# Semaphore offsets and redundant waits across the grid preparation, expert-weight split, residual load and output store

A Trainium2 kernel in raw Bass, reviewed for correctness before it was run.

## The reference

~~~python
import numpy as np
import jax
import jax.numpy as jnp
def _softmax(x, axis=-1):
    return jax.nn.softmax(x, axis=axis)
def _gelu(x):
    return jax.nn.gelu(x, approximate=True)
def _silu(x):
    return jax.nn.silu(x)
def _sigmoid(x):
    return jax.nn.sigmoid(x)
def _layernorm(x, axis=-1, eps=1e-05):
    m = jnp.mean(x, axis=axis, keepdims=True)
    v = jnp.var(x, axis=axis, keepdims=True)
    return (x - m) / jnp.sqrt(v + eps)
def _scatter_add(tgt, idx, src, axis=0):
    return tgt.at[idx].add(src)
def _segment_sum(src, seg, n):
    return jax.ops.segment_sum(src, seg, n)
kernel_name = 'mk_adaln_ffn_d2_seqx_r4_fa6ca3'
def setup_inputs(seed: int=0):
    np.random.seed(seed)
    _w = jnp.asarray
    def _rec_inputs():
        import jax
        import jax.numpy as jnp
        _rk = jax.random.key(seed)
        x = -1.394e-06 + 0.9999 * jax.random.normal(jax.random.fold_in(_rk, 1), (4, 512, 512), jnp.float32)
        _lenS = 512 - jax.random.randint(jax.random.fold_in(_rk, 7), (4,), 0, max(1, 512 // 4) + 1, jnp.int32)
        _lenS2 = 512 - jax.random.randint(jax.random.fold_in(_rk, 8), (4,), 0, max(1, 512 // 4) + 1, jnp.int32)
        cond_2048 = -0.00499425 + 1.0058 * jax.random.normal(jax.random.fold_in(_rk, 11), (4, 512), jnp.float32)
        return (x, cond_2048)
    x, cond_2048 = _rec_inputs()
    def _L0_cond_setup():
        import jax, jax.numpy as jnp
        import numpy as np
        B, T, D = (16, 128, 512)
        key = jax.random.key(seed)
        k0, k1, k2, k3 = jax.random.split(key, 4)
        scale = 1.0 / np.sqrt(D)
        return {'initial_state': jax.random.normal(k0, (B, D), jnp.float32), 'inputs': jax.random.normal(k1, (B, T, D), jnp.float32), 'W_ih': jax.random.normal(k2, (D, 3 * D), jnp.float32) * scale, 'W_hh': jax.random.normal(k3, (D, 3 * D), jnp.float32) * scale, 'b_ih': jnp.zeros((3 * D,), jnp.float32), 'b_hh': jnp.zeros((3 * D,), jnp.float32)}
    _L0_cond_all = _L0_cond_setup()
    _L0_cond_in = {k: v for k, v in _L0_cond_all.items() if k in ('W_ih', 'W_hh', 'b_ih', 'b_hh')}
    del _L0_cond_all
    def _L0_ffn_setup():
        import jax, jax.numpy as jnp
        import numpy as np
        NUM_EXPERTS = 8
        RANK = 16
        TOP_K = 2
        SCALING = 32.0 / RANK
        IN_F = 512
        OUT_F = 512
        key = jax.random.key(seed)
        k1, k2, k3, k4, k5 = jax.random.split(key, 5)
        B, T = (4, 512)
        x = jax.random.normal(k1, (B, T, IN_F), dtype=jnp.float32)
        bound_w = 1.0 / np.sqrt(IN_F)
        weight = jax.random.uniform(k2, (OUT_F, IN_F), jnp.float32, -bound_w, bound_w)
        lora_A = jax.random.uniform(k3, (NUM_EXPERTS, RANK, IN_F), jnp.float32, -bound_w, bound_w)
        lora_B = 0.02 * jax.random.normal(k4, (NUM_EXPERTS, OUT_F, RANK), dtype=jnp.float32)
        router_w = jax.random.uniform(k5, (NUM_EXPERTS, IN_F), jnp.float32, -bound_w, bound_w)
        return {'x': x, 'weight': weight, 'lora_A': lora_A, 'lora_B': lora_B, 'router_w': router_w}
    _L0_ffn_all = _L0_ffn_setup()
    _L0_ffn_in = {k: v for k, v in _L0_ffn_all.items() if k in ('weight', 'lora_A', 'lora_B', 'router_w')}
    del _L0_ffn_all
    def _L1_cond_setup():
        import jax, jax.numpy as jnp
        import numpy as np
        N, C, L_IN, L_OUT = (32, 64, 512, 512)
        key = jax.random.key(seed)
        k1, k2 = jax.random.split(key)
        inp = jax.random.normal(k1, (N, C, L_IN), dtype=jnp.float32)
        grid = jax.random.uniform(k2, (N, L_OUT), dtype=jnp.float32) * 2.0 - 1.0
        return {'input': inp, 'grid': grid, 'padding_mode': 1, 'align_corners': 1}
    _L1_cond_all = _L1_cond_setup()
    _L1_cond_in = {k: v for k, v in _L1_cond_all.items() if k in ()}
    del _L1_cond_all
    def _L1_ffn_setup():
        import jax, jax.numpy as jnp
        import numpy as np
        NUM_EXPERTS = 8
        TOP_K = 2
        key = jax.random.key(seed)
        ks = jax.random.split(key, 7)
        B, S, H, I, E = (4, 512, 512, 512, NUM_EXPERTS)
        sc = 0.02
        return {'hidden_states': jax.random.normal(ks[0], (B, S, H), dtype=jnp.float32), 'gate_w': jax.random.normal(ks[1], (E, H), dtype=jnp.float32) * sc, 'gate_b': jax.random.normal(ks[2], (E,), dtype=jnp.float32) * sc, 'w1': jax.random.normal(ks[3], (E, 2 * I, H), dtype=jnp.float32) * sc, 'b1': jax.random.normal(ks[4], (E, 2 * I), dtype=jnp.float32) * sc, 'w2': jax.random.normal(ks[5], (E, H, I), dtype=jnp.float32) * sc, 'b2': jax.random.normal(ks[6], (E, H), dtype=jnp.float32) * sc}
    _L1_ffn_all = _L1_ffn_setup()
    _L1_ffn_in = {k: v for k, v in _L1_ffn_all.items() if k in ('gate_w', 'gate_b', 'w1', 'b1', 'w2', 'b2')}
    del _L1_ffn_all
    return {'x': x, 'cond_2048': cond_2048, 'L0_cond_W_ih': _L0_cond_in['W_ih'], 'L0_cond_W_hh': _L0_cond_in['W_hh'], 'L0_cond_b_ih': _L0_cond_in['b_ih'], 'L0_cond_b_hh': _L0_cond_in['b_hh'], 'L0_ffn_weight': _L0_ffn_in['weight'], 'L0_ffn_lora_A': _L0_ffn_in['lora_A'], 'L0_ffn_lora_B': _L0_ffn_in['lora_B'], 'L0_ffn_router_w': _L0_ffn_in['router_w'], 'L1_ffn_gate_w': _L1_ffn_in['gate_w'], 'L1_ffn_gate_b': _L1_ffn_in['gate_b'], 'L1_ffn_w1': _L1_ffn_in['w1'], 'L1_ffn_b1': _L1_ffn_in['b1'], 'L1_ffn_w2': _L1_ffn_in['w2'], 'L1_ffn_b2': _L1_ffn_in['b2']}
def reference(x, cond_2048, L0_cond_W_ih, L0_cond_W_hh, L0_cond_b_ih, L0_cond_b_hh, L0_ffn_weight, L0_ffn_lora_A, L0_ffn_lora_B, L0_ffn_router_w, L1_ffn_gate_w, L1_ffn_gate_b, L1_ffn_w1, L1_ffn_b1, L1_ffn_w2, L1_ffn_b2):
    import jax
    import jax.numpy as jnp
    def _L0_cond_ref(initial_state, inputs, W_ih, W_hh, b_ih, b_hh):
        import jax, jax.numpy as jnp
        import numpy as np
        B, T, D = (16, 128, 512)
        def cell(h, x):
            gi = x @ W_ih + b_ih
            gh = h @ W_hh + b_hh
            i_r, i_z, i_n = jnp.split(gi, 3, axis=-1)
            h_r, h_z, h_n = jnp.split(gh, 3, axis=-1)
            r = jax.nn.sigmoid(i_r + h_r)
            z = jax.nn.sigmoid(i_z + h_z)
            n = jnp.tanh(i_n + r * h_n)
            h_new = (1.0 - z) * n + z * h
            return (h_new, h_new)
        xs = jnp.swapaxes(inputs, 0, 1)
        _, hs = jax.lax.scan(cell, initial_state, xs)
        return jnp.swapaxes(hs, 0, 1)
    def _L0_ffn_ref(x, weight, lora_A, lora_B, router_w):
        import jax, jax.numpy as jnp
        import numpy as np
        NUM_EXPERTS = 8
        RANK = 16
        TOP_K = 2
        SCALING = 32.0 / RANK
        IN_F = 512
        OUT_F = 512
        B, T, D = x.shape
        N = B * T
        base = jnp.einsum('btd,od->bto', x, weight)
        logits = jnp.einsum('btd,ed->bte', x, router_w)
        probs = jax.nn.softmax(logits, axis=-1)
        topk_vals, topk_idx = jax.lax.top_k(probs, TOP_K)
        topk_vals = topk_vals / topk_vals.sum(axis=-1, keepdims=True)
        w_dense = jnp.zeros((N, NUM_EXPERTS), dtype=x.dtype).at[jnp.arange(N)[:, None], topk_idx.reshape(N, TOP_K)].set(topk_vals.reshape(N, TOP_K))
        x_flat = x.reshape(N, D)
        Ax = jnp.einsum('nd,erd->ner', x_flat, lora_A)
        expert_out = jnp.einsum('ner,ne,eor->no', Ax, w_dense, lora_B) * SCALING
        return base + expert_out.reshape(B, T, OUT_F)
    def _L1_cond_ref(input, grid, padding_mode, align_corners):
        import jax, jax.numpy as jnp
        import numpy as np
        N, C, L_IN, L_OUT = (32, 64, 512, 512)
        L = input.shape[2]
        if align_corners:
            ix = (grid + 1.0) * 0.5 * (L - 1)
        else:
            ix = ((grid + 1.0) * L - 1.0) * 0.5
        x0 = jnp.floor(ix)
        w1 = ix - x0
        w0 = 1.0 - w1
        i0 = x0.astype(jnp.int32)
        i1 = i0 + 1
        i0c = jnp.clip(i0, 0, L - 1)
        i1c = jnp.clip(i1, 0, L - 1)
        v0 = jnp.take_along_axis(input, i0c[:, None, :], axis=2)
        v1 = jnp.take_along_axis(input, i1c[:, None, :], axis=2)
        if padding_mode:
            return w0[:, None, :] * v0 + w1[:, None, :] * v1
        else:
            m0 = ((i0 >= 0) & (i0 < L)).astype(input.dtype)
            m1 = ((i1 >= 0) & (i1 < L)).astype(input.dtype)
            return (w0 * m0)[:, None, :] * v0 + (w1 * m1)[:, None, :] * v1
    def _L1_ffn_ref(hidden_states, gate_w, gate_b, w1, b1, w2, b2):
        import jax, jax.numpy as jnp
        import numpy as np
        NUM_EXPERTS = 8
        TOP_K = 2
        B, S, H = hidden_states.shape
        x = hidden_states.reshape(-1, H)
        logits = x @ gate_w.T + gate_b
        top_vals, top_idx = jax.lax.top_k(logits, TOP_K)
        routing = jax.nn.softmax(top_vals.astype(jnp.float32), axis=-1).astype(x.dtype)
        out = jnp.zeros_like(x)
        E = w1.shape[0]
        for e in range(E):
            h = x @ w1[e].T + b1[e]
            x_glu = h[:, 0::2]
            x_lin = h[:, 1::2]
            y = x_glu * jax.nn.sigmoid(1.702 * x_glu) * (x_lin + 1.0)
            ye = y @ w2[e].T + b2[e]
            we = jnp.sum(routing * (top_idx == e), axis=-1)
            out = out + ye * we[:, None]
        return out.reshape(B, S, H)
    x = x + _L0_ffn_ref(_L0_cond_ref(cond_2048, x, L0_cond_W_ih, L0_cond_W_hh, L0_cond_b_ih, L0_cond_b_hh), L0_ffn_weight, L0_ffn_lora_A, L0_ffn_lora_B, L0_ffn_router_w)
    x = x + _L1_ffn_ref(_L1_cond_ref(x, cond_2048, 1, 1), L1_ffn_gate_w, L1_ffn_gate_b, L1_ffn_w1, L1_ffn_b1, L1_ffn_w2, L1_ffn_b2)
    return x
_drawn_inputs = setup_inputs
def setup_inputs(seed=0):
    import zlib
    import numpy as np
    out = dict(_drawn_inputs(seed))
    spreads = {'L0_cond_b_ih': (0.0, 0.1), 'L0_cond_b_hh': (0.0, 0.305)}
    factors = {'L1_ffn_gate_b': 3.988, 'L1_ffn_b1': 8.0, 'L1_ffn_b2': 4.114}
    for name, (base, spread) in spreads.items():
        noise = np.random.default_rng([zlib.crc32(name.encode()), seed]).standard_normal(out[name].shape)
        drawn = base * np.exp(spread * noise) if base else spread * noise
        out[name] = jnp.asarray(drawn.astype(out[name].dtype))
    for name, factor in factors.items():
        out[name] = (out[name] * factor).astype(out[name].dtype)
    return out
~~~

## The kernel before

This version passed the check below.

Parts that the change does not touch are left out, as marked.

~~~python
import numpy as np
import concourse.bass as bass
from concourse import mybir
from contextlib import ExitStack
F32 = mybir.dt.float32
F16 = mybir.dt.float16
I32 = mybir.dt.int32
U32 = mybir.dt.uint32
ACT = mybir.ActivationFunctionType
ALU = mybir.AluOpType
B, T, D = 4, 512, 512
P = 128
K = D // P
TB = 64
NB = T // TB
N = B * TB
G3 = 3 * K
E = 8
RANK = 16
HALF = (K * 2 * D + K * D) // 2
HEAD = 12
ITERS = 4
STEPS = (TB - HEAD) // ITERS
CHUNK = 512
CONV = 2 * 2 * HALF // CHUNK
TT = N // P
LORA_SCALE = 32.0 / RANK
AS, WS = 16.0, 64.0
PS = AS * WS
YS = AS / (PS * PS)
LEAD = 8
FREE = LEAD - 1
ORDER = [("up", 0), ("up", 1), ("down", 0), ("up", 2), ("down", 1), ("gi", 0), ("up", 3), ("down", 2),
         ("up", 4), ("down", 3), ("gi", 1), ("up", 5), ("down", 4), ("up", 6), ("down", 5), ("up", 7),
         ("down", 6), ("gi", 2), ("down", 7)]
PARTS = ((0, 0), (1, 0), (0, 1))
UP = [(half, k, w, a) for half in range(2) for k in range(K) for w, a in PARTS]
DOWN = [(h, w, a) for h in range(K) for w, a in PARTS]
GI = [(k, w, a) for k in range(K) for w, a in PARTS]
SIZE = {"up": len(UP), "down": len(DOWN), "gi": len(GI)}
# ... lines 41 to 45 left out
def adaln_ffn_kernel(nc, x, h0, grid, w_ih, w_hh, b_ih, b_hh, w_base, lora_a, lora_b, w_router,
                     w_gate, b_gate, w_moe, b1, b2, ident, sel_rank, sel_all, iota_e, iota_f, out):
    scratch = nc.dram_tensor("moe_split", (2 * E, P, 2, HALF), F16).ap()
    ctx = ExitStack()
    with ctx:
        def sb(name, shape, dt):
            return ctx.enter_context(nc.sbuf_tensor(name, shape, dt))
        def pb(name):
            return ctx.enter_context(nc.psum_tensor(name, [P, 512], F32))
        def sem(name):
            return ctx.enter_context(nc.semaphore(name))
# ... lines 57 to 70 left out
        iotf = sb("iotf", [P, 2 * K], F32)
        bi = sb("bi", [P, G3], F32)
        bh = sb("bh", [P, G3], F32)
        bn = sb("bn", [P, K, B], F32)
        b1s = sb("b1s", [P, E, 2, K], F32)
        b1sig = sb("b1sig", [P, E, K], F32)
        b2s = sb("b2s", [E, D], F32)
        gi = sb("gi", [P, G3, B, 2 * TB], F32)
        xc = sb("xc", [P, K, N], F32)
        xs = sb("xs", [P, 2, K, N], F16)
# ... lines 81 to 134 left out
        names = """
            const_in bias_in wih_in whh_in l0_in x_in xres_in grid_in
            setup_dve setup_act weights_split moe_lo moe_hi
            h_ready gates_mm r_pre n_pre z_pre r_done n_done z_done gru_chain h_kept
            x_hi x_split gi_mm gi_done
            hx_copied h_hi h_lo router_mm top_diff top_prob dense_w top_chain wt_mm wt_done
            ax_mm wx_done axw_done ax_hi ax_lo l0_mm x1_done x1_hi x1_lo
            sample_mm sample_done sample_hi sample_lo wb_mm wb_act wb_dve
            up_mm sig_done act_done y_done y_hi y_lo down_mm final_done out_stored
            grid_chain grid_done
        """.split()
        S = {n: sem(n) for n in names}
        stage_in = [sem("stage_in_a"), sem("stage_in_b")]
        stored = [sem("stored_a"), sem("stored_b")]
        w_in = [sem("w_in_a"), sem("w_in_b")]
        passed = {e.engine: sem(f"passed_{n}") for n, e in (("dve", nc.vector), ("pool", nc.gpsimd))}
        block = ctx.enter_context(nc.Block())
        TOP_CHAIN = 11
        GRU_CHAIN = 8
        GRID_CHAIN = 11 + 7 * K
        OPS = GRID_CHAIN // STEPS
        assert OPS * STEPS == GRID_CHAIN
        PAIR = pieces(("up", "down", "gi"))
        PAIR_FFN = pieces(("up", "down"))
        ONLY_GI = pieces(("gi",))
        def apart(engine):
            engine.sem_inc(passed[engine.engine], 1)
        @block.sync
        def _(sp):
            sp.dma_start(wm32[0], w_ih).then_inc(S["wih_in"], 16)
            sp.dma_start(xc[:, :, :], x[0]).then_inc(S["x_in"], 16)
            for dst, src in ((bi[:, :], b_ih), (bh[:, :], b_hh), (h[:, :, :], h0),
                             (b1s[:, :, :, :], b1), (b2s[:, :], b2),
                             (bg16[:, :], b_gate.to_broadcast([P, E]))):
                sp.dma_start(dst, src).then_inc(S["bias_in"], 16)
            sp.dma_start(wm32[1], w_hh).then_inc(S["whh_in"], 16)
            for dst, src in ((st_base, w_base), (st_la, lora_a), (st_lb, lora_b)):
                sp.dma_start(dst, src).then_inc(S["l0_in"], 16)
            for dst, src in ((idt[:, :], ident), (selr[:, :], sel_rank), (sela[:, :, :], sel_all),
                             (iote[:, :], iota_e), (iotf[:, :], iota_f), (wr[:, :, :], w_router),
                             (wg[:, :, :], w_gate)):
                sp.dma_start(dst, src).then_inc(S["const_in"], 16)
            sp.wait_ge(S["x_split"], 1)
            sp.dma_start(xc[:, :, :], x[1]).then_inc(S["x_in"], 16)
            sp.wait_ge(S["weights_split"], 3)
            def load_half(n, par):
                sp.dma_start(wm32[0][:, par * HALF:(par + 1) * HALF],
                             w_moe[bass.ds(n, 1)] if not isinstance(n, int) else w_moe[n:n + 1]
                             ).then_inc(stage_in[par], 16)
            load_half(0, 0)
            load_half(1, 1)
            def pair(it, more):
                for q in range(4):
                    if q == 0:
                        sp.wait_ge(S["grid_chain"], it * GRID_CHAIN)
                        sp.dma_start(g_in, grid[bass.ds(it, 1)].to_broadcast([P, D])
                                     if not isinstance(it, int) else grid[it:it + 1].to_broadcast([P, D])
                                     ).then_inc(S["grid_in"], 16)
                    n = it * 4 + q
                    sp.wait_ge(S["moe_lo"], (it * 4 + (q + 1)) * (HALF // CHUNK))
                    dst = scratch[bass.ds(n, 1)] if not isinstance(n, int) else scratch[n:n + 1]
                    sp.dma_start(dst, wm[:, 1, q % 2]).then_inc(stored[q % 2], 16)
                    if more or q < 2:
                        load_half(it * 4 + (q + 2), q % 2)
            with sp.Fori(0, ITERS - 1) as it:
                pair(it, True)
            pair(ITERS - 1, False)
            for par in range(2):
                sp.wait_ge(stored[par], 16 * E)
            experts = scratch.rearrange("(e h) p l n -> e p h (l n)", h=2)
            def ffn_block(f, x_next):
                if x_next:
                    sp.wait_ge(S["x1_done"], f * 2)
                    sp.dma_start(xc[:, :, :], x[bass.ds((f + 2) % NB, 1)]).then_inc(S["x_in"], 16)
                    sp.wait_ge(S["x_split"], f + 3)
                else:
                    sp.wait_ge(S["x1_done"], f * 2)
                src = x[f:f + 1] if isinstance(f, int) else x[bass.ds(f, 1)]
                sp.dma_start(xc[:, :, :], src).then_inc(S["xres_in"], 16)
                def loads(it):
                    for e in range(2):
                        sp.wait_ge(S["down_mm"], f * 32 + it * 8 + K * (e + 1))
                        sp.dma_start(wm[:, e].rearrange("p h l n -> p h (l n)"),
                                     experts[bass.ds(it * 2 + e, 1)]).then_inc(w_in[e], 16)
                with sp.Fori(0, ITERS) as it:
                    loads(it)
                sp.wait_ge(S["final_done"], f * 2 + 2)
                dst = out[f:f + 1] if isinstance(f, int) else out[bass.ds(f, 1)]
                sp.dma_start(dst, x1[:, :, :]).then_inc(S["out_stored"], 16)
            with sp.Fori(0, NB - 1) as f:
                ffn_block(f, True)
            ffn_block(NB - 1, False)
            sp.wait_ge(S["out_stored"], 16 * NB)
        @block.tensor
        def _(pe):
            mm = nc.tensor.matmul
            def gru(t, wb_f=None):
                pe.wait_ge(S["h_ready"], t + 1)
                for g in (0, 2, 1):
                    if g == 1 and wb_f is not None:
                        pe.wait_ge(S["wb_dve"], wb_f + 1)
                    for j in range(K):
                        col = (g * K + j) * P
                        for k in range(K):
                            for w in range(2):
                                last = mm(pg[g][:, j], whh[:, w, k, col:col + P], hs[:, k],
                                          start=(k == 0 and w == 0), stop=(k == K - 1 and w == 1))
                    last.then_inc(S["gates_mm"], 1)
            def gi_piece(m, bank, done, j):
                k, w, a = GI[j]
                if j == 0 and not (isinstance(done, int) and done <= 0):
                    pe.wait_ge(S["gi_done"], done)
                lhs = wih[:, w, k, m * P:(m + 1) * P] if isinstance(m, int) else wih[:, w, k, bass.ds(m * P, P)]
                i = mm(bank[:, 0:N], lhs, xs[:, a, k], start=(j == 0), stop=(j == len(GI) - 1))
                if j == len(GI) - 1:
                    i.then_inc(S["gi_mm"], 1)
            def up_piece(f, it, i, j):
                half, k, w, a = UP[j]
                e, tile = i // K, i % K
                if j == 0:
                    if tile == 0:
                        pe.wait_ge(w_in[e], (f * ITERS + it + 1) * 16)
                    if i == 0:
                        pe.wait_ge(S["sample_lo"], f + 1)
# ... lines 259 to 264 left out
                if j == len(UP) - 1:
                    r.then_inc(S["up_mm"], 1)
            def down_piece(f, it, i, j):
                hh, w, a = DOWN[j]
                e, tile = i // K, i % K
                if j == 0:
                    pe.wait_ge(S["y_lo"], f * 32 + it * 8 + (i + 1 + LEAD))
                at = K * 2 * D + tile * D + hh * P
                r = mm(bank_acc[hh // 2][:, (hh % 2) * N:(hh % 2 + 1) * N],
                       wm[:, e, at // HALF, w, at % HALF:at % HALF + P], ys[:, i % 2, a],
                       start=False, stop=False, skip_group_check=True)
                if j == len(DOWN) - 1:
                    r.then_inc(S["down_mm"], 1)
            def head(s, f, t):
                if s == 1:
# ... lines 280 to 284 left out
                if s in (3, 10):
                    which = int(s == 10)
                    pe.wait_ge(S["dense_w"], f * 2 + which + 1)
                    for tt in range(TT):
# ... lines 289 to 326 left out
                if s == 11:
# ... lines 328 to 331 left out
                    for e in range(E):
                        if e == 6 and t is not None:
                            pe.wait_ge(S["z_pre"], t + 1)
                        last = mm(p_wb(e), sela[:, e], wt[:, :], start=True, stop=True)
                    last.then_inc(S["wb_mm"], 1)
            def blk(g, gru_on, ffn_on, gi_on):
                f = g - 1
                for s in range(HEAD):
                    if gru_on:
                        gru(g * TB + s)
                    if ffn_on:
                        head(s, f, g * TB + s if gru_on else None)
                slots = PAIR if ffn_on and gi_on else PAIR_FFN if ffn_on else ONLY_GI
                with pe.Fori(0, ITERS) as it:
                    for s in range(STEPS):
                        if gru_on:
                            gru(g * TB + it * STEPS + (HEAD + s), f if ffn_on and s == 0 else None)
                        for kind, i, j in slots[s]:
                            if kind == "gi":
                                if ffn_on and i == 0 and j == 0:
                                    pe.wait_ge(S["wb_dve"], f + 1)
                                gi_piece(it * 3 + i, bank_gi, g * G3 + it * 3 + (i + G3), j)
                            if kind == "up":
                                up_piece(f, it, i, j)
# ... lines 356 to 358 left out
            pe.wait_ge(S["weights_split"], 1)
            for m in range(G3):
                for j in range(len(GI)):
                    gi_piece(m, (bank_gi, bank_acc[0])[m % 2], m - 1, j)
# ... lines 363 to 366 left out
            blk(0, True, False, True)
            pe.wait_ge(S["weights_split"], 4)
            pe.wait_ge(S["grid_done"], 1)
            with pe.Fori(1, NB) as g:
                blk(g, True, True, True)
            blk(NB, False, True, False)
        @block.scalar
        def _(act):
            def run(dst, src, func, **kw):
                return nc.scalar.activation(dst, src, func, **kw)
            def gru_r(t):
                act.wait_ge(S["r_pre"], t + 1)
                run(rg[:, :, :], pre[:, 0], ACT.Sigmoid, scale=1 / PS).then_inc(S["r_done"], 1)
            def gru_nz(t):
                act.wait_ge(S["n_pre"], t + 1)
                run(ng[:, :, :], na[:, :, :], ACT.Tanh, scale=1 / PS).then_inc(S["n_done"], 1)
                act.wait_ge(S["z_pre"], t + 1)
                run(zg[:, :, :], pre[:, 1], ACT.Sigmoid, scale=1 / PS).then_inc(S["z_done"], 1)
            def gi_out(m, bank, chunk, col):
                act.wait_ge(S["gi_mm"], chunk * G3 + (m + 1))
                src = bank[:, 0:N].rearrange("p (b t) -> p b t", t=TB)
                if isinstance(m, int) and isinstance(col, int):
                    dst, bias = gi[:, m, :, col:col + TB], bi[:, m:m + 1]
                else:
                    dst, bias = gi[:, bass.ds(m, 1), :, bass.ds(col, TB)], bi[:, bass.ds(m, 1)]
                run(dst, src, ACT.Identity, bias=bias).then_inc(S["gi_done"], 1)
            def x_hi(chunk):
                act.wait_ge(S["x_in"], (chunk + 1) * 16)
                act.wait_ge(S["gi_mm"], chunk * G3)
                run(xs[:, 0], xc[:, :, :], ACT.Copy, scale=AS).then_inc(S["x_hi"], 1)
            def head_mid(s, f):
                if s == 5:
                    act.wait_ge(S["axw_done"], f + 1)
                    run(axs[:, 0], axw[:, :], ACT.Copy).then_inc(S["ax_hi"], 1)
                if s == 6:
                    act.wait_ge(S["x1_done"], f * 2 + 2)
                    run(x1s[:, 0], x1[:, :, :], ACT.Copy, scale=AS).then_inc(S["x1_hi"], 1)
                if s == 8:
                    act.wait_ge(S["sample_done"], f + 1)
                    run(hxs[:, 0], hx[:, :, :], ACT.Copy).then_inc(S["sample_hi"], 1)
            def head_end(s, f):
                if s == 0:
                    act.wait_ge(S["h_kept"], f * TB + TB)
                    run(hx[:, :, :], hf[:, :, :, :].rearrange("p k b t -> p k (b t)"), ACT.Copy).then_inc(S["hx_copied"], 1)
                    act.wait_ge(S["hx_copied"], f + 1)
                    act.wait_ge(S["up_mm"], f * 32)
                    run(hxs[:, 0], hx[:, :, :], ACT.Copy).then_inc(S["h_hi"], 1)
                if s in (1, 8):
                    which = int(s == 8)
                    act.wait_ge(S["top_diff"], f * 2 + which + 1)
                    run(tpr[:, :, :], tdf[:, :, :], ACT.Sigmoid, scale=1 / AS).then_inc(S["top_prob"], 1)
                if s in (3, 10):
                    which = int(s == 10)
                    act.wait_ge(S["wt_mm"], f * 2 + which + 1)
                    run(wt[:, :], p_wt, ACT.Copy).then_inc(S["wt_done"], 1)
                if s == 4:
                    act.wait_ge(S["ax_mm"], f + 1)
                    run(wx[:, :], bank_acc[0][:, 0:N], ACT.Copy, scale=LORA_SCALE / WS).then_inc(S["wx_done"], 1)
                if s == 7:
                    act.wait_ge(S["sample_mm"], f + 1)
                    for q in range(2):
                        i = run(hx[:, 2 * q:2 * q + 2, :].rearrange("p k n -> p (k n)"), bank_acc[q][:, :], ACT.Copy, scale=1 / WS)
                    i.then_inc(S["sample_done"], 1)
                if s == 11:
                    act.wait_ge(S["wb_mm"], f + 1)
                    for q in range(2):
                        run(wb[:, 2 * q:2 * q + 2, :].rearrange("p k n -> p (k n)"), bank_up[q][:, :], ACT.Copy,
                            scale=YS).then_inc(S["wb_act"], 1)
            def tile_mid(f, it, i):
                act.wait_ge(S["y_done"], f * 32 + it * 8 + (i + 1 + LEAD))
                act.wait_ge(S["down_mm"], f * 32 + it * 8 + (i + FREE))
                run(ys[:, i % 2, 0], lin[:, i % 2], ACT.Copy).then_inc(S["y_hi"], 1)
            def tile_end(f, it, i):
                act.wait_ge(S["up_mm"], f * 32 + it * 8 + (i + 1))
                act.wait_ge(S["y_done"], f * 32 + it * 8 + (i + FREE))
                run(glu[:, i % 2], bank_up[i % 2][:, 0:N], ACT.Sigmoid, scale=1.702 / PS,
                    bias=b1sig[:, bass.ds(it * 2 + i // K, 1), i % K]).then_inc(S["sig_done"], 1)
            def blk(g, gru_on, ffn_on, gi_on):
                f = g - 1
                for s in range(HEAD):
# ... lines 447 to 454 left out
                    if gi_on and s == 2:
                        x_hi(g + 1)
                slots = PAIR if ffn_on and gi_on else PAIR_FFN if ffn_on else ONLY_GI
                ups, gis = ended(slots, "up"), ended(slots, "gi")
                with act.Fori(0, ITERS) as it:
                    for s in range(STEPS):
                        t = g * TB + it * STEPS + (HEAD + s)
                        if gru_on:
                            gru_r(t)
                        if ffn_on and s:
                            for i in ups[s - 1]:
                                tile_mid(f, it, i)
                        if gru_on:
                            gru_nz(t)
                        if ffn_on:
                            for i in ups[s]:
                                tile_end(f, it, i)
                        for q in gis[s]:
                            gi_out(it * 3 + q, bank_gi, g + 1, ((g + 1) % 2) * TB)
                        if not ffn_on:
                            for c in range(CONV):
                                if c * STEPS // CONV == s:
                                    moe_hi(it, c)
                    assert not ups[STEPS - 1]
            def moe_hi(it, c):
                per = HALF // CHUNK
                q = c // per
                if c % per == 0:
                    act.wait_ge(stage_in[q % 2], (it * 2 + (q // 2 + 1)) * 16)
                    act.wait_ge(stored[q % 2], (it * 2 + q // 2) * 16)
                at = (c % per) * CHUNK
                run(wm[:, 1, q % 2, 0, at:at + CHUNK], wm32[0][:, (q % 2) * HALF + at:(q % 2) * HALF + at + CHUNK],
                    ACT.Copy, scale=WS).then_inc(S["moe_hi"], 1)
            act.wait_ge(S["wih_in"], 16)
            wih_f = wih[:, :].rearrange("p l k n -> p l (k n)")
            whh_f = whh[:, :].rearrange("p l k n -> p l (k n)")
            run(wih_f[:, 0], wm32[0], ACT.Copy, scale=WS).then_inc(S["setup_act"], 1)
            x_hi(0)
            act.wait_ge(S["whh_in"], 16)
            run(whh_f[:, 0], wm32[1], ACT.Copy, scale=WS).then_inc(S["setup_act"], 1)
            act.wait_ge(S["bias_in"], 16 * 6)
            run(b2s[:, :], b2s[:, :], ACT.Copy, scale=PS).then_inc(S["setup_act"], 1)
            act.wait_ge(S["l0_in"], 48)
            run(wbase[:, 0].rearrange("p k n -> p (k n)"), st_base, ACT.Copy, scale=WS)
            run(wla[:, 0].rearrange("p k n -> p (k n)"), st_la, ACT.Copy, scale=WS)
            run(wlb[:, 0], st_lb, ACT.Copy, scale=WS).then_inc(S["setup_act"], 1)
            act.wait_ge(S["setup_dve"], 8)
            for m in range(G3):
                gi_out(m, (bank_gi, bank_acc[0])[m % 2], 0, 0)
            blk(0, True, False, True)
            with act.Fori(1, NB) as g:
                blk(g, True, True, True)
            blk(NB, False, True, False)
        @block.vector
        def _(dve):
            V = nc.vector
            tt_, ts_, stt_ = V.tensor_tensor, V.tensor_scalar, V.scalar_tensor_tensor
            def gru(t, base, static=False):
                n = [0]
                def link(i):
                    n[0] += 1
                    i.then_inc(S["gru_chain"], 1)
                    dve.wait_ge(S["gru_chain"], t * GRU_CHAIN + n[0])
                col = bass.ds(base, 1) if not isinstance(base, int) else slice(base, base + 1)
                def gates(g):
                    return gi[:, g * K:(g + 1) * K, :, col]
# ... lines 521 to 534 left out
                dve.wait_ge(S["z_done"], t + 1)
                if not (isinstance(t, int) and t == 0):
                    dve.wait_ge(S["h_kept"], t)
                link(tt_(zd[:, :, :], dh[:, :, :], zg[:, :, :], ALU.mult))
# ... lines 539 to 541 left out
                assert n[0] == GRU_CHAIN, n
            def x_lo(chunk):
                dve.wait_ge(S["x_hi"], chunk + 1)
                stt_(xs[:, 1], xc[:, :, :], AS, xs[:, 0], ALU.mult, ALU.subtract).then_inc(S["x_split"], 1)
            def top_a(which, f):
# ... lines 547 to 553 left out
                if which:
                    link(tt_(lg[:, :, :], p_log, bg16[:, :].unsqueeze(1).to_broadcast([P, TT, E]), ALU.add))
                else:
                    link(V.tensor_copy(lg[:, :, :], p_log))
                for tt in range(TT):
# ... lines 559 to 566 left out
                assert n[0] == 7
            def top_b(which, f):
                n = [7]
                base = (f * 2 + which) * TOP_CHAIN
                def link(i):
                    n[0] += 1
                    i.then_inc(S["top_chain"], 1)
                    dve.wait_ge(S["top_chain"], base + n[0])
                dve.wait_ge(S["top_prob"], f * 2 + which + 1)
                for tt in range(TT):
                    for c in range(2):
                        link(ts_(tw[:, c, tt], iote[:, :], tif[:, tt, c:c + 1], tpr[:, tt, c:c + 1], ALU.is_equal, ALU.mult))
                tt_(tw[:, 2], tw[:, 0], tw[:, 1], ALU.add).then_inc(S["dense_w"], 1)
                assert n[0] == TOP_CHAIN
            def head(s, f):
                if s == 0:
                    dve.wait_ge(S["h_hi"], f + 1)
                    tt_(hxs[:, 1], hx[:, :, :], hxs[:, 0], ALU.subtract).then_inc(S["h_lo"], 1)
                if s in (1, 8):
                    top_a(int(s == 8), f)
                if s in (2, 9):
                    top_b(int(s == 9), f)
                if s == 4:
                    dve.wait_ge(S["wx_done"], f + 1)
                    tt_(axw[:, :], bank_acc[0][:, N:2 * N], wx[:, :], ALU.mult).then_inc(S["axw_done"], 1)
                if s == 5:
                    dve.wait_ge(S["l0_mm"], f + 1)
                    dve.wait_ge(S["xres_in"], f * 16 + 16)
                    dve.wait_ge(S["out_stored"], f * 16)
                    for q in range(2):
                        sl = slice(2 * q, 2 * q + 2)
                        stt_(x1[:, sl, :].rearrange("p k n -> p (k n)"), bank_up[q][:, :], 1 / PS,
                             xc[:, sl, :].rearrange("p k n -> p (k n)"), ALU.mult, ALU.add).then_inc(S["x1_done"], 1)
                if s == 6:
                    dve.wait_ge(S["x1_hi"], f + 1)
                    stt_(x1s[:, 1], x1[:, :, :], AS, x1s[:, 0], ALU.mult, ALU.subtract).then_inc(S["x1_lo"], 1)
                if s == 10:
                    dve.wait_ge(S["sample_hi"], f + 1)
                    tt_(hxs[:, 1], hx[:, :, :], hxs[:, 0], ALU.subtract).then_inc(S["sample_lo"], 1)
                if s == 11:
                    dve.wait_ge(S["wb_mm"], f + 1)
                    ts_(wb[:, 4:6, :].rearrange("p k n -> p (k n)"), bank_gi[:, :], YS, None, ALU.mult)
                    ts_(wb[:, 6:8, :].rearrange("p k n -> p (k n)"), bank_g[1][:, :], YS, None,
                        ALU.mult).then_inc(S["wb_dve"], 1)
            def tile(f, it, i):
                e = it * 2 + i // K
                dve.wait_ge(S["up_mm"], f * 32 + it * 8 + (i + 1))
                dve.wait_ge(S["y_lo"], f * 32 + it * 8 + (i + FREE))
                if i == 0:
                    dve.wait_ge(S["wb_act"], f * 2 + 2)
                    dve.wait_ge(S["wb_dve"], f + 1)
                dve.wait_ge(S["sig_done"], f * 32 + it * 8 + (i + 1))
                stt_(lin[:, i % 2], bank_up[i % 2][:, N:2 * N], b1s[:, bass.ds(e, 1), 1, i % K],
                     wb[:, bass.ds(e, 1)], ALU.add, ALU.mult)
                stt_(glu[:, i % 2], bank_up[i % 2][:, 0:N], b1s[:, bass.ds(e, 1), 0, i % K],
                     glu[:, i % 2], ALU.add, ALU.mult).then_inc(S["act_done"], 1)
            def moe_lo(it, c):
# ... lines 624 to 629 left out
            def blk(g, gru_on, ffn_on, gi_on):
                f = g - 1
                if gru_on:
                    dve.wait_ge(S["gi_done"], g * G3 + G3)
                for s in range(HEAD):
                    if gru_on:
# ... lines 636 to 638 left out
                    if gi_on and s == 3:
                        x_lo(g + 1)
                slots = PAIR if ffn_on and gi_on else PAIR_FFN if ffn_on else ONLY_GI
                ups = ended(slots, "up")
                with dve.Fori(0, ITERS) as it:
                    for s in range(STEPS):
                        if gru_on:
                            gru(g * TB + it * STEPS + (HEAD + s), (g % 2) * TB + it * STEPS + (HEAD + s))
                        if ffn_on:
                            for i in ups[s]:
                                tile(f, it, i)
                        else:
                            for c in range(CONV):
                                if c * STEPS // CONV == s:
                                    moe_lo(it, c)
                if ffn_on:
                    dve.wait_ge(S["down_mm"], f * 32 + (32 + LEAD))
                    for q in range(2):
                        v = x1[:, 2 * q:2 * q + 2, :].rearrange("p k n -> p (k n)")
# ... lines 658 to 673 left out
            step(ts_(h[:, :, :], h[:, :, :], AS, None, ALU.mult))
            dve.wait_ge(S["setup_act"], 1)
            stt_(wih_f[:, 1], wm32[0], WS, wih_f[:, 0], ALU.mult, ALU.subtract).then_inc(S["weights_split"], 1)
            x_lo(0)
            dve.wait_ge(S["setup_act"], 2)
            stt_(whh_f[:, 1], wm32[1], WS, whh_f[:, 0], ALU.mult, ALU.subtract).then_inc(S["weights_split"], 1)
            step(V.tensor_copy(hs[:, :, 0], h[:, :, :]))
            tt_(hs[:, :, 1], h[:, :, :], hs[:, :, 0], ALU.subtract).then_inc(S["h_ready"], 1)
            dve.wait_ge(S["setup_act"], 4)
            stt_(wbase[:, 1].rearrange("p k n -> p (k n)"), st_base, WS, wbase[:, 0].rearrange("p k n -> p (k n)"),
                 ALU.mult, ALU.subtract)
            stt_(wla[:, 1].rearrange("p k n -> p (k n)"), st_la, WS, wla[:, 0].rearrange("p k n -> p (k n)"),
                 ALU.mult, ALU.subtract).then_inc(S["weights_split"], 1)
            stt_(wlb[:, 1], st_lb, WS, wlb[:, 0], ALU.mult, ALU.subtract).then_inc(S["weights_split"], 1)
            dve.wait_ge(S["const_in"], 16 * 7)
            blk(0, True, False, True)
            with dve.Fori(1, NB) as g:
                blk(g, True, True, True)
            blk(NB, False, True, False)
        @block.gpsimd
        def _(pool):
            Q = nc.gpsimd
            def keep(t, col):
                pool.wait_ge(S["h_ready"], t + 2)
                apart(pool)
                dst = hf[:, :, :, col:col + 1] if isinstance(col, int) else hf[:, :, :, bass.ds(col, 1)]
                Q.tensor_copy(dst, h[:, :, :]).then_inc(S["h_kept"], 1)
            def grid_op(j, it):
                b = it * GRID_CHAIN
                if j == 0:
                    pool.wait_ge(S["grid_in"], it * 16 + 16)
                else:
                    pool.wait_ge(S["grid_chain"], b + j)
                apart(pool)
                ts, tt, cp = Q.tensor_scalar, Q.tensor_tensor, Q.tensor_copy
                if j == 0:
                    i = ts(g_t, g_in, 1.0, 0.5 * (D - 1), ALU.add, ALU.mult)
                elif j == 1:
                    i = cp(g_int, g_t)
                elif j == 2:
                    i = cp(g_i0, g_int)
                elif j == 3:
                    i = tt(g_w1, g_i0, g_t, ALU.subtract)
                elif j == 4:
                    i = ts(g_w1, g_w1, 0.0, None, ALU.is_gt)
                elif j == 5:
                    i = tt(g_i0, g_i0, g_w1, ALU.subtract)
                elif j == 6:
                    i = tt(g_w1, g_t, g_i0, ALU.subtract)
                elif j == 7:
                    i = ts(g_w0, g_w1, -WS, WS, ALU.mult, ALU.add)
                elif j == 8:
                    i = ts(g_w1, g_w1, WS, None, ALU.mult)
                elif j == 9:
                    i = ts(g_i1, g_i0, -1.0, float(D - 2), ALU.max, ALU.min)
                elif j == 10:
                    i = ts(g_i0, g_i0, 0.0, float(D - 1), ALU.max, ALU.min)
                else:
                    k, o = (j - 11) // 7, (j - 11) % 7
                    hi, lo = gm[:, 0, bass.ds(it, 1), k], gm[:, 1, bass.ds(it, 1), k]
# ... lines 734 to 743 left out
                    elif o == 5:
                        i = cp(hi, g_a)
                    else:
                        i = tt(lo, g_a, hi, ALU.subtract)
                i.then_inc(S["grid_chain"], 1)
            def tile_y(f, it, i):
                pool.wait_ge(S["act_done"], f * 32 + it * 8 + (i + 1 + LEAD))
                Q.tensor_tensor(lin[:, i % 2], glu[:, i % 2], lin[:, i % 2], ALU.mult).then_inc(S["y_done"], 1)
                pool.wait_ge(S["y_hi"], f * 32 + it * 8 + (i + 1))
                Q.tensor_tensor(ys[:, i % 2, 1], lin[:, i % 2], ys[:, i % 2, 0], ALU.subtract).then_inc(S["y_lo"], 1)
            def blk(g, gru_on, ffn_on, gi_on):
                f = g - 1
                for s in range(HEAD):
                    if ffn_on and s == 0:
                        pool.wait_ge(S["hx_copied"], f + 1)
                    if gru_on:
                        keep(g * TB + s, s)
                    if ffn_on and s == 4:
                        pool.wait_ge(S["ax_hi"], f + 1)
                        Q.tensor_tensor(axs[:, 1], axw[:, :], axs[:, 0], ALU.subtract).then_inc(S["ax_lo"], 1)
                slots = PAIR if ffn_on and gi_on else PAIR_FFN if ffn_on else ONLY_GI
                ups = ended(slots, "up")
                with pool.Fori(0, ITERS) as it:
                    for s in range(STEPS):
                        if gru_on:
                            keep(g * TB + it * STEPS + (HEAD + s), it * STEPS + (HEAD + s))
                        if ffn_on:
                            for i in ups[s]:
                                tile_y(f, it, i)
                        else:
                            for j in range(s * OPS, (s + 1) * OPS):
                                grid_op(j, it)
            for n in ("act_done", "y_done", "y_lo", "down_mm"):
                Q.sem_inc(S[n], LEAD)
            pool.wait_ge(S["const_in"], 16 * 7)
            pool.wait_ge(S["weights_split"], 4)
            blk(0, True, False, True)
            pool.wait_ge(S["grid_chain"], ITERS * GRID_CHAIN)
            Q.tensor_copy(g_a[:, 0:1], g_a[:, 1:2]).then_inc(S["grid_done"], 1)
            with pool.Fori(1, NB) as g:
                blk(g, True, True, True)
            blk(NB, False, True, False)
def kernel(**inputs):
    import numpy as _np
    import concourse.bacc as _bacc
    from concourse import mybir as _mybir
    from concourse.bass_utils import run_bass_kernel_spmd as _run
    a = {k: _np.asarray(v) for k, v in inputs.items()}
    eye = _np.eye(P, dtype=_np.float32)
    def rows(w):
        return w.reshape(-1, P, w.shape[-1]).transpose(1, 0, 2)
    w1 = a["L1_ffn_w1"].reshape(E, D, 2, D).transpose(0, 3, 2, 1)
    w1 = w1.reshape(E, K, P, 2 * D).transpose(0, 2, 1, 3).reshape(E, P, 2 * K * D)
    w2 = a["L1_ffn_w2"].transpose(0, 2, 1).reshape(E, K, P, D).transpose(0, 2, 1, 3).reshape(E, P, K * D)
    moe = _np.concatenate([w1, w2], axis=2).reshape(E, P, 2, HALF).transpose(0, 2, 1, 3).reshape(2 * E, P, HALF)
    b1 = a["L1_ffn_b1"].reshape(E, K, P, 2).transpose(2, 0, 3, 1)
    arrays = {
        "x": a["x"].reshape(B, NB, TB, K, P).transpose(1, 4, 3, 0, 2).reshape(NB, P, K, N),
        "h0": a["cond_2048"].reshape(B, K, P).transpose(2, 1, 0),
        "grid": a["cond_2048"],
        "w_ih": rows(a["L0_cond_W_ih"]).reshape(P, -1),
        "w_hh": rows(a["L0_cond_W_hh"]).reshape(P, -1),
        "b_ih": a["L0_cond_b_ih"].reshape(G3, P).T,
        "b_hh": a["L0_cond_b_hh"].reshape(G3, P).T,
        "w_base": rows(a["L0_ffn_weight"].T).reshape(P, -1),
        "lora_a": rows(a["L0_ffn_lora_A"].reshape(E * RANK, D).T).reshape(P, -1),
# ... lines 810 to 824 left out
    args = [nc.dram_tensor(f"in_{k}", v.shape, _mybir.dt.from_np(v.dtype), kind="ExternalInput").ap()
            for k, v in arrays.items()]
    out = nc.dram_tensor("out", (NB, P, K, N), F32, kind="ExternalOutput").ap()
    adaln_ffn_kernel(nc, *args, out)
    r = _run(nc, [{f"in_{k}": v for k, v in arrays.items()}], core_ids=[0])
    got = _np.asarray(r.results[0]["out"])
    return _np.ascontiguousarray(got.reshape(NB, P, K, B, TB).transpose(3, 0, 4, 2, 1).reshape(B, T, D))
~~~

## The change

The change removes waits whose first-trip threshold was zero. The Pool engine pre-loads `grid_chain`, both `stored` semaphores and `out_stored` with one unit at start, as it already does with `LEAD` for four others, and every wait on them moves up by that unit. Waits that other waits already imply or that were for zero are dropped (`x1_done` on the sync engine, `gi_mm` for chunk 0). The reuse of `hxs` is now guarded by `down_mm`, which already carries a lead, in place of `up_mm`.

~~~diff
--- before.py
+++ after.py
@@ -185,9 +185,9 @@
             load_half(1, 1)
             def pair(it, more):
                 for q in range(4):
                     if q == 0:
-                        sp.wait_ge(S["grid_chain"], it * GRID_CHAIN)
+                        sp.wait_ge(S["grid_chain"], it * GRID_CHAIN + 1)
                         sp.dma_start(g_in, grid[bass.ds(it, 1)].to_broadcast([P, D])
                                      if not isinstance(it, int) else grid[it:it + 1].to_broadcast([P, D])
                                      ).then_inc(S["grid_in"], 16)
                     n = it * 4 + q
@@ -199,17 +199,14 @@
             with sp.Fori(0, ITERS - 1) as it:
                 pair(it, True)
             pair(ITERS - 1, False)
             for par in range(2):
-                sp.wait_ge(stored[par], 16 * E)
+                sp.wait_ge(stored[par], 16 * E + 16)
             experts = scratch.rearrange("(e h) p l n -> e p h (l n)", h=2)
             def ffn_block(f, x_next):
                 if x_next:
-                    sp.wait_ge(S["x1_done"], f * 2)
                     sp.dma_start(xc[:, :, :], x[bass.ds((f + 2) % NB, 1)]).then_inc(S["x_in"], 16)
                     sp.wait_ge(S["x_split"], f + 3)
-                else:
-                    sp.wait_ge(S["x1_done"], f * 2)
                 src = x[f:f + 1] if isinstance(f, int) else x[bass.ds(f, 1)]
                 sp.dma_start(xc[:, :, :], src).then_inc(S["xres_in"], 16)
                 def loads(it):
                     for e in range(2):
@@ -223,9 +220,9 @@
                 sp.dma_start(dst, x1[:, :, :]).then_inc(S["out_stored"], 16)
             with sp.Fori(0, NB - 1) as f:
                 ffn_block(f, True)
             ffn_block(NB - 1, False)
-            sp.wait_ge(S["out_stored"], 16 * NB)
+            sp.wait_ge(S["out_stored"], 16 * NB + 16)
         @block.tensor
         def _(pe):
             mm = nc.tensor.matmul
             def gru(t, wb_f=None):
@@ -391,9 +388,10 @@
                     dst, bias = gi[:, bass.ds(m, 1), :, bass.ds(col, TB)], bi[:, bass.ds(m, 1)]
                 run(dst, src, ACT.Identity, bias=bias).then_inc(S["gi_done"], 1)
             def x_hi(chunk):
                 act.wait_ge(S["x_in"], (chunk + 1) * 16)
-                act.wait_ge(S["gi_mm"], chunk * G3)
+                if not isinstance(chunk, int) or chunk:
+                    act.wait_ge(S["gi_mm"], chunk * G3)
                 run(xs[:, 0], xc[:, :, :], ACT.Copy, scale=AS).then_inc(S["x_hi"], 1)
             def head_mid(s, f):
                 if s == 5:
                     act.wait_ge(S["axw_done"], f + 1)
@@ -408,9 +406,9 @@
                 if s == 0:
                     act.wait_ge(S["h_kept"], f * TB + TB)
                     run(hx[:, :, :], hf[:, :, :, :].rearrange("p k b t -> p k (b t)"), ACT.Copy).then_inc(S["hx_copied"], 1)
                     act.wait_ge(S["hx_copied"], f + 1)
-                    act.wait_ge(S["up_mm"], f * 32)
+                    act.wait_ge(S["down_mm"], f * 32 + LEAD)
                     run(hxs[:, 0], hx[:, :, :], ACT.Copy).then_inc(S["h_hi"], 1)
                 if s in (1, 8):
                     which = int(s == 8)
                     act.wait_ge(S["top_diff"], f * 2 + which + 1)
@@ -480,9 +478,9 @@
                 per = HALF // CHUNK
                 q = c // per
                 if c % per == 0:
                     act.wait_ge(stage_in[q % 2], (it * 2 + (q // 2 + 1)) * 16)
-                    act.wait_ge(stored[q % 2], (it * 2 + q // 2) * 16)
+                    act.wait_ge(stored[q % 2], (it * 2 + (q // 2 + 1)) * 16)
                 at = (c % per) * CHUNK
                 run(wm[:, 1, q % 2, 0, at:at + CHUNK], wm32[0][:, (q % 2) * HALF + at:(q % 2) * HALF + at + CHUNK],
                     ACT.Copy, scale=WS).then_inc(S["moe_hi"], 1)
             act.wait_ge(S["wih_in"], 16)
@@ -591,9 +589,9 @@
                     tt_(axw[:, :], bank_acc[0][:, N:2 * N], wx[:, :], ALU.mult).then_inc(S["axw_done"], 1)
                 if s == 5:
                     dve.wait_ge(S["l0_mm"], f + 1)
                     dve.wait_ge(S["xres_in"], f * 16 + 16)
-                    dve.wait_ge(S["out_stored"], f * 16)
+                    dve.wait_ge(S["out_stored"], f * 16 + 16)
                     for q in range(2):
                         sl = slice(2 * q, 2 * q + 2)
                         stt_(x1[:, sl, :].rearrange("p k n -> p (k n)"), bank_up[q][:, :], 1 / PS,
                              xc[:, sl, :].rearrange("p k n -> p (k n)"), ALU.mult, ALU.add).then_inc(S["x1_done"], 1)
@@ -698,9 +696,9 @@
                 apart(pool)
                 dst = hf[:, :, :, col:col + 1] if isinstance(col, int) else hf[:, :, :, bass.ds(col, 1)]
                 Q.tensor_copy(dst, h[:, :, :]).then_inc(S["h_kept"], 1)
             def grid_op(j, it):
-                b = it * GRID_CHAIN
+                b = it * GRID_CHAIN + 1
                 if j == 0:
                     pool.wait_ge(S["grid_in"], it * 16 + 16)
                 else:
                     pool.wait_ge(S["grid_chain"], b + j)
@@ -774,12 +772,16 @@
                             for j in range(s * OPS, (s + 1) * OPS):
                                 grid_op(j, it)
             for n in ("act_done", "y_done", "y_lo", "down_mm"):
                 Q.sem_inc(S[n], LEAD)
+            Q.sem_inc(S["grid_chain"], 1)
+            Q.sem_inc(S["out_stored"], 16)
+            for s in stored:
+                Q.sem_inc(s, 16)
             pool.wait_ge(S["const_in"], 16 * 7)
             pool.wait_ge(S["weights_split"], 4)
             blk(0, True, False, True)
-            pool.wait_ge(S["grid_chain"], ITERS * GRID_CHAIN)
+            pool.wait_ge(S["grid_chain"], ITERS * GRID_CHAIN + 1)
             Q.tensor_copy(g_a[:, 0:1], g_a[:, 1:2]).then_inc(S["grid_done"], 1)
             with pool.Fori(1, NB) as g:
                 blk(g, True, True, True)
             blk(NB, False, True, False)
~~~

## The check

The check is the build for the chip, then a run in the instruction-level simulator with its race detector on. The run must end, and the outputs must be finite and agree with the reference within bounds. The ways it can end:

A. it passes
B. a data race: two accesses to the same memory (SBUF, PSUM or DRAM) that nothing orders, a PSUM bank conflict among them
C. a semaphore race: a wait that different increments can meet, or an increment or clear that is not ordered with a wait and can change what the wait sees
D. deadlock or hang: instructions wait on each other for ever, whether the build finds the cycle, the simulator stops, or the run times out
E. NaN or inf turns up in an output or on the way
F. wrong values: finite, but they differ from the reference by more than the check allows
G. a read of memory that was never written or still holds another tile's data, or an access out of bounds
H. the build refuses the kernel: no space, an operand or instruction that the hardware rules do not allow, or a check of the builder such as low-precision accumulation
I. the chip stops the program with an error

## The review, before the run

**`stored[0..1]`.** Pool adds 16 once, and each parity gets E = 8 DMA stores of 16, so the end value is 144. Sync waits for `16 * E + 16` = 144.
- ACT waits `(it * 2 + (q // 2 + 1)) * 16`. The values per parity run 16, 32, …, 128, which is the Pool unit plus all earlier stores.
- Only Pool can meet the first threshold of 16. The first store needs `moe_lo`, which is taken to follow `moe_hi` (its body is left out), and `moe_hi` follows that ACT wait. Each later store likewise follows the ACT wait before it, so no two sources compete.

**`out_stored`.** Pool adds 16. DVE waits `f * 16 + 16` before it overwrites `x1`, so f = 0 needs the Pool unit and f = 1 needs 32, meaning store 0 has landed. Store f follows `final_done`, which DVE raises after its own wait. The last wait is `16 * NB + 16` = 144 = 16 + 8·16.

**`grid_chain`.** GRID_CHAIN = 11 + 28 = 39, STEPS = 13 and OPS = 3.
- Pool adds 1 first. Op j of trip `it`, for j ≥ 1, waits 39·it + 1 + j, which is exactly the count after j ops.
- Sync waits 39·it + 1 before it refills `g_in`, so all 39 ops of the earlier trips are complete.
- At trip 0 the next increment comes from op 0, which waits on `grid_in`, whose DMA follows the sync wait.
- The closing wait, 157, matches 1 + 4·39.

**`xc` without the `x1_done` waits.** The reader to protect is DVE's residual add of block f-1.
- Sync has just passed `final_done >= f*2` at the end of the previous `ffn_block`.
- `final_done` follows DVE's wait on `down_mm`. That leads back through `y_lo`, `up_mm`, `sample_lo`, `x1_lo` and `x1_hi` to ACT's wait `x1_done >= f*2` for block f-1. The order is therefore carried by semaphores as well as by DVE program order.
- At f = 0 the removed wait was for zero. The refill after `x[1]` still rests on all expert stores, whose `moe_lo` work follows `x_lo(1)` on DVE.
- The second load into `xc` keeps its `x_split >= f + 3` wait. In the last block the previous `final_done` wait is 14, the same number the removed wait had.

**`hxs[:, 0]` under `down_mm`.** ACT must not overwrite it while up matmuls of the previous block read it.
- `f * 32 + LEAD` means every earlier down tile is finished. Each down tile waits on `y_lo`, which descends from the up tile of the same number, and up tile 7 also precedes down tile 7 on PE. The new wait is stronger than the old one.
- For f = 0 the value 8 comes from Pool alone. Down tiles of block f depend on `h_hi` through the head, so they cannot reach the semaphore early.

**Deadlock.** The last down tile of a block needs ACT's `tile_mid`. ACT finishes every `tile_mid` inside the step loop, since `assert not ups[STEPS - 1]` holds, before it reaches the new wait. Block NB, which has no GRU, has the same order. The Pool increments come before Pool's first wait, so they always execute.

**`x_hi(0)`.** The skipped wait was for zero. Chunk 1, an integer too, still waits for `gi_mm >= 12`.

**Build and numerics.** The new wait expressions have forms already used elsewhere, such as `f * 16 + 16`. The loop name `s` in the Pool block shadows nothing used later. No arithmetic, shape, tile or bank changes.

**Least trusted place.** `Q.sem_inc(s, 16)` and the same increment on `out_stored` put an engine increment on semaphores that DMAs also increment. The Trainium skill's page "DMA: Bandwidth & Descriptors" advises a dedicated semaphore that is 0 at first DMA use, with waits at multiples of 16. Here the value is 16 at first use. All waits remain multiples of 16, and the preset is ordered before the first DMA in each case. A strict checker could still object, but the ordering leaves no ambiguity about which increments meet a wait. Left-out lines could hold another wait on these semaphores, but the change covers every visible one.

Chances: A 88%, B 2%, C 4%, D 2%, E 0.5%, F 1%, G 0.5%, H 1.5%, I 0.5%.

Forecast: A

## The result

The version passed the check.

## Which parts matter

Each of these was run through the same check:

- the change without its part at lines 203 to 211 (from `sp.wait_ge(stored[par], 16 * E)`) of the kernel before: passed the check
- the change without its part at lines 227 to 395 (from `sp.wait_ge(S["out_stored"], 16 * NB)`) of the kernel before: failed with a semaphore race ("SemaphoreRace: The program ends on core 0 but no engine of the core is ordered after these semaphore increments. Wait for each on core 0 before the program ends (a plain Pool drain also waits for Pool's own DMAs): /   semaphore $161 out_stored: SP (I-265) (incremented it to 144)")
- the change without its part at lines 778 to 781 (from `pool.wait_ge(S["const_in"], 16 * 7)`) of the kernel before: deadlocked ("DeadlockException: Deadlock detected! / simulate(): machine quiescent with 43 timeline(s) still parked — deadlock: /   core 0 I-12016: parked on SemWait { wait: SyncWait { sync_type: semaphore, id: 107, ant_name: Some("grid_in"), wait_mode: sem_ge_reg, wait_value: None, wait_reg: Some("Pool_tmp_12013") }, receive_overhead_ns: 8 }")

## Why

The change passes because every semaphore that Pool newly pre-loads has its printed waits moved by the same amount. The waits it drops are implied by others or were for zero.

**`grid_chain`.** Sync waits `it * GRID_CHAIN + 1` before it refills `g_in`. Pool's ops count from `b = it * GRID_CHAIN + 1`. In code order on Pool, `Q.sem_inc(S["grid_chain"], 1)` comes before Pool's first wait, so it depends on nothing.

The run without the part at lines 778 to 781 shows what the unit is for. It lacks the new increments and keeps the old closing wait.
- At `it = 0` sync waits for 1 before the `g_in` DMA.
- Pool's op 0 waits for `grid_in`, which only that DMA raises.
- Op 0 makes the first `grid_chain` increment, and only after that wait.

So Pool waits for sync and sync for Pool. The tool found Pool parked on `grid_in`. By reading, ACT and sync would also block on `stored`: ACT's first threshold is 16 and the first store follows `moe_lo`, which is taken to follow `moe_hi` (its body is left out). That second cycle is not shown separately.

The opposite slip, `b` left at `it * GRID_CHAIN`, would let op j start one op early. Not run.

**`out_stored`.** Pool gives 16 and eight stores give 128, in all 144. DVE's largest wait is 7·16 + 16 = 128, so only the last line, `sp.wait_ge(S["out_stored"], 16 * NB + 16)`, covers the last store. The run without lines 227 to 395 kept a final wait of 128 and failed: no engine was ordered after the increment to 144. That part also holds the `x_hi` condition, but the message names `out_stored` alone.

**`stored`.** The end value per parity is 16 + 8·16 = 144. Yet the run without lines 203 to 211, where sync waits for only 128, still passed. The new number is therefore not needed for this check.

A likely reason, by reading, is that a later DMA covers the last stores. Sync issues the `xc` load for `x[2]` after them, and `x_hi(2)` waits `x_in` >= 48. Then `x_lo(2)` raises `x_split` to 3, which sync awaits before any expert load. The Trainium skill's page "DMA: Bandwidth & Descriptors" says a completion increment lands only after earlier writes of that DMA engine, and that 128-partition tiles use all 16 engines. After the last `out` store there is no such later DMA. That this is how the simulator decides is not run.

**`xc`.** The same run kept both `x1_done` waits, and the full change, without them, passed too. They are redundant. At f > 0, sync has already passed `final_done` at f·2. DVE is taken to raise it (the line is among those left out) after the block's `down_mm` wait, and so after its residual add. At f = 0 the dropped wait was for zero.

**`hxs[:, 0]`.** ACT now waits `down_mm` >= `f * 32 + LEAD`. A down tile needs `y_lo`, which descends through `act_done` from the up tile of the same number, so the new wait implies the old one. A missing `LEAD` would set the threshold eight down tiles too low. Neither form of this part was run alone.

**Not settled.** The parts for ACT's `stored` threshold, DVE's `out_stored` threshold and Pool's `b` were not removed singly. For these the full pass and the counts carry the argument.

## On a chip

The simulator accepted `Q.sem_inc` of 16 on `stored` and `out_stored` before their first DMA, whereas the Trainium skill's page "DMA: Bandwidth & Descriptors" says to dedicate a semaphore to DMA and that it must be 0 at first DMA use. No chip run is shown, so whether the preset is harmless there is open.

## The review in hindsight

The forecast was right. What decided it was working each pre-loaded semaphore to its end value (144, 144, 157), and finding the Pool increments ahead of Pool's first wait. The line "Pool increments come before Pool's first wait, so they always execute" names the right thing to check: the deadlocked run shows that the increments are needed, though no run moved them behind a wait. The final `out_stored` count matches the tool's 144.

The `xc` section also held: it derived the order without `x1_done`, and the version passed both with and without those waits. The place named as least trusted, a Pool increment on a DMA semaphore, raised no objection from the checker.

One gap, which did not affect the forecast: the review matched sync's `stored` wait to 144 but did not ask whether it was the only thing ordering the last expert stores. The run that left it at 128 passed. Following the later `xc` load on the same queue through `x_in` and `x_split` would have suggested this.

## What to carry to other kernels

When a semaphore is given a starting value, list every wait on it and move each by that amount, the last wait of the program included: here a final wait left at 128 instead of 144 was a semaphore race. Check also that the starting increment sits before any wait of the engine that makes it; in the run without the increments, the kernel deadlocked. Whether a DMA semaphore may start at a value other than 0 on a chip is not settled by this pass. A wait that can be weakened without failing is not proof that nothing needs ordering: look for the other wait that covers the same accesses.
